# A change to a kernel

A Trainium2 kernel in raw Bass. Each change is traced through the code before it is run; then its result is given, and at the end why.

## The inputs

From the reference program:

~~~python
kernel_name = 'mk_seq_preln_d1_jaxref_r4_f7f46e'
_drawn_inputs = setup_inputs
def setup_inputs(seed: int=0):
    np.random.seed(seed)
    _w = jnp.asarray
    def _L0_attn_setup():
        import jax, jax.numpy as jnp
        import numpy as np
        B, S, D, N = (16, 512, 256, 16)
        key = jax.random.key(seed)
        ks = jax.random.split(key, 8)
        sc = lambda d: 1.0 / np.sqrt(d)
        return {'x': jax.random.normal(ks[0], (B, S, D), jnp.float32), 'WA': jax.random.normal(ks[1], (N, D), jnp.float32) * sc(D), 'WB': jax.random.normal(ks[2], (N, D), jnp.float32) * sc(D), 'WC': jax.random.normal(ks[3], (D, N), jnp.float32) * sc(N), 'WD': jax.random.normal(ks[4], (D, D), jnp.float32) * sc(D), 'bD': jax.random.normal(ks[5], (D,), jnp.float32) * 0.01, 'Wg': jax.random.normal(ks[6], (D, D), jnp.float32) * sc(D), 'bg': jax.random.normal(ks[7], (D,), jnp.float32) * 0.01}
    _L0_attn_in = _L0_attn_setup()
    def _L0_ffn_setup():
        import jax, jax.numpy as jnp
        import numpy as np
        B, S, H = (2, 512, 256)
        E, K, F_EXP, F_SHARED = (16, 2, 128, 256)
        key = jax.random.key(seed)
        ks = jax.random.split(key, 9)
        sc = 1.0 / np.sqrt(H)
        scf = 1.0 / np.sqrt(F_EXP)
        scfs = 1.0 / np.sqrt(F_SHARED)
        return {'x': jax.random.normal(ks[0], (B, S, H), dtype=jnp.float32), 'router_w': jax.random.normal(ks[1], (H, E), dtype=jnp.float32) * sc, 'gate_w': jax.random.normal(ks[2], (E, H, F_EXP), dtype=jnp.float32) * sc, 'up_w': jax.random.normal(ks[3], (E, H, F_EXP), dtype=jnp.float32) * sc, 'down_w': jax.random.normal(ks[4], (E, F_EXP, H), dtype=jnp.float32) * scf, 'shared_gate_w': jax.random.normal(ks[5], (H, F_SHARED), dtype=jnp.float32) * sc, 'shared_up_w': jax.random.normal(ks[6], (H, F_SHARED), dtype=jnp.float32) * sc, 'shared_down_w': jax.random.normal(ks[7], (F_SHARED, H), dtype=jnp.float32) * scfs}
    _L0_ffn_in = _L0_ffn_setup()
    _d = {'L0_attn_x': _L0_attn_in['x'], 'L0_attn_WA': _L0_attn_in['WA'], 'L0_attn_WB': _L0_attn_in['WB'], 'L0_attn_WC': _L0_attn_in['WC'], 'L0_attn_WD': _L0_attn_in['WD'], 'L0_attn_bD': _L0_attn_in['bD'], 'L0_attn_Wg': _L0_attn_in['Wg'], 'L0_attn_bg': _L0_attn_in['bg'], 'L0_ffn_router_w': _L0_ffn_in['router_w'], 'L0_ffn_gate_w': _L0_ffn_in['gate_w'], 'L0_ffn_up_w': _L0_ffn_in['up_w'], 'L0_ffn_down_w': _L0_ffn_in['down_w'], 'L0_ffn_shared_gate_w': _L0_ffn_in['shared_gate_w'], 'L0_ffn_shared_up_w': _L0_ffn_in['shared_up_w'], 'L0_ffn_shared_down_w': _L0_ffn_in['shared_down_w']}
    _x0 = _d['L0_attn_x']
    _d['L0_attn_x'] = jax.random.normal(jax.random.fold_in(jax.random.key(seed), 1), (16, 512, 256), dtype=_x0.dtype)
    del _x0
    return _d
def setup_inputs(seed=0):
    import zlib
    import numpy as np
    out = dict(_drawn_inputs(seed))
    spreads = {}
    factors = {'L0_attn_bD': 7.758, 'L0_attn_bg': 8.0}
    for name, (base, spread) in spreads.items():
        noise = np.random.default_rng([zlib.crc32(name.encode()), seed]).standard_normal(out[name].shape)
        drawn = base * np.exp(spread * noise) if base else spread * noise
        out[name] = jnp.asarray(drawn.astype(out[name].dtype))
    for name, factor in factors.items():
        out[name] = (out[name] * factor).astype(out[name].dtype)
    return out
~~~

## The kernel

This version passes the check below. Parts that the changes do not touch are left out, as marked.

~~~python
from contextlib import ExitStack
import concourse.bass as bass
from concourse import mybir
ALU = mybir.AluOpType
ACT = mybir.ActivationFunctionType
AX_X = mybir.AxisListType.X
F32 = mybir.dt.float32
F32R = mybir.dt.float32r
BF16 = mybir.dt.bfloat16
I32 = mybir.dt.int32
U32 = mybir.dt.uint32
P = 128
EPS = 1e-5
RSQRT_SEED = 1597463007.0
def preln_gated_scan_and_routed_experts(nc, x, wa_t, wb_t, wc_t, wgd_t, bias, router_w, gate_w, up_w, down_w,
                                        shared_gu, shared_down, out):
    B, S, D = x.shape
    N = wa_t.shape[1]
    E = router_w.shape[1]
    F = gate_w.shape[2]
    TOP = 2
    T = B * S
    KC = D // P
    J = S // P
    REGION = T + P
    ROWS = E // 2 * REGION
    HALF = 2 * (-(-(T // P + E - 1) // 8) * 4)
    PAIRS = HALF
    TILES = 2 * PAIRS
    GU = KC * 2 * F
    NOWHERE = 2 ** 30
    W = 16
    SLOTS = 4
    RING = 8
# ... lines 35 to 37 left out
    best_rows = nc.dram_tensor("best_rows", (ROWS, META1), F32, kind="Internal").ap()
    second_rows = nc.dram_tensor("second_rows", (ROWS, ROW - H2), F32, kind="Internal").ap()
    sums = nc.dram_tensor("sums", (ROWS, D), F32, kind="Internal").ap()
    x_blocks = x.rearrange("b (j p) d -> p b j d", p=P)
    out_rows = out.rearrange("b s d -> (b s) d")
    with ExitStack() as ctx:
        def sb(name, shape, dt=F32):
            return ctx.enter_context(nc.sbuf_tensor(name, shape, dt))
        def psum(name, shape, dt=F32):
            return ctx.enter_context(nc.psum_tensor(name, shape, dt))
        def sem(name):
            return ctx.enter_context(nc.semaphore(name))
        ring = sb("ring", [P, SLOTS * J, ROW])
# ... lines 51 to 69 left out
        wd_hi = sb("wd_hi", [P, E, D], F32R)
        part_a = ctx.enter_context(ExitStack())
        def sb_a(name, shape, dt=F32):
            return part_a.enter_context(nc.sbuf_tensor(name, shape, dt))
        raw_w = sb_a("raw_w", [P, E, GU])
        raw_down = sb_a("raw_down", [P, E, D])
# ... lines 76 to 116 left out
        def staged(b, size, at=0):
            return late[:, b * 4 * D + at:b * 4 * D + at + size]
# ... lines 119 to 126 left out
        w_lo = sb("w_lo", [P, E, GU], F32R)
        wd_lo = sb("wd_lo", [P, E, D], F32R)
        w_hi = sb("w_hi", [P, E, GU], F32R)
# ... lines 130 to 155 left out
        raw_down_in = sem("raw_down_in")
        w_hi_ready = sem("w_hi_ready")
        w_lo_ready = sem("w_lo_ready")
        wd_hi_ready = sem("wd_hi_ready")
        wd_lo_ready = sem("wd_lo_ready")
# ... lines 161 to 211 left out
        sent1 = [sem(f"sent1{i}") for i in range(4)]
# ... lines 213 to 233 left out
        NEWTON = 12
        EXPONENT = 2 ** 23
        PASSES = ((0, 0), (0, 1), (1, 0))
        gate_bank, up_bank, shared_out, c_bank = (dn, dn), (cb, gu), (dn, cb), (gu, cb)
        block = ctx.enter_context(nc.Block())
        def wait_apart(eng, semaphore, value):
            eng.wait_ge(semaphore, value)
            eng.nop(nofuse=True)
        def known(s, least):
            return not isinstance(s, int) or s >= least
        def half_steps(eng, half):
            for s in range(-1, 4):
                half(s, s % 4, s // 4)
            with eng.Fori(1, B // 4 - 1) as i:
                for m in range(4):
                    half(4 * i + m, m, i)
            for s in range(B - 4, B + 1):
                half(s, s % 4, s // 4)
        def has_front(s):
            return not isinstance(s, int) or s + 1 < B
        def has_back(s):
            return not isinstance(s, int) or 0 <= s < B
        def gu_bank(p):
            return zv[p][:].rearrange("q (h w) -> q h w", h=2)
        @block.sync
        def _(sp):
            def load_x(b, m, n):
                if known(b, SLOTS):
                    wait_apart(sp, xc_ready, 2 * (b - SLOTS) + 2)
                sp.dma_start(xs[:, J * m:J * m + J, :], x_blocks[:, b, :, :]).then_inc(x_in[m], W)
            def load_expert(e):
                gate_up = raw_w[:, bass.ds(e, 1), :].rearrange("q e (c g f) -> q e c g f", c=KC, g=2)[:, 0]
                sp.dma_start(gate_up[:, :, 0, :], gate_w[e].rearrange("(c q) f -> q c f", q=P)).then_inc(raw_w_in, W)
                sp.dma_start(gate_up[:, :, 1, :], up_w[e].rearrange("(c q) f -> q c f", q=P)).then_inc(raw_w_in, W)
                sp.dma_start(raw_down[:, bass.ds(e, 1), :], down_w[e][:, None, :]).then_inc(raw_down_in, W)
            load_x(0, 0, 0)
            sp.dma_start(raw_wgd.rearrange("q (c n) -> q c n", c=KC), wgd_t.rearrange("(c q) n -> q c n", q=P)).then_inc(
# ... lines 271 to 287 left out
            def fill(rows, at, end, semaphore):
                regions = rows.rearrange("(g r) d -> r g d", r=REGION)
                nowhere = fill_rows[:, None, at:end].to_broadcast([P, E // 2, end - at])
                sp.dma_start(regions[0:P], nowhere).then_inc(semaphore, W)
                sp.dma_start(regions[REGION - P:REGION], nowhere).then_inc(semaphore, W)
# ... lines 293 to 302 left out
            for e in range(B - 4, B):
                load_expert(e)
            fill(sums, 0, D, sums_filled)
            wait_apart(sp, tab_ready, 2)
            for m in range(SLOTS):
                wait_apart(sp, sent0[m], W * J * B // SLOTS)
                wait_apart(sp, sent1[m], W * J * B // SLOTS)
            regs = [sp.alloc_register(f"row_reg{m}") for m in range(8)]
            def starts_of(first):
                sp.load(regs, starts[0:1, bass.ds(first, 8)])
                return [sp.snap(r, min_val=0, max_val=ROWS - P) for r in regs]
            def load_best(q, r, at):
                for h in range(2):
                    sp.dma_start(ring[:, 2 * r + h, 0:META1], best_rows[bass.ds(at[h], P), :]).then_inc(rows_in[r], W)
            def load_second(q, r, at):
                for h in range(2):
                    sp.dma_start(ring[:, 2 * r + h, H2:ROW], second_rows[bass.ds(at[h], P), :]).then_inc(rows_in[r], W)
            def load_sums(q, r, at):
                for h in range(2):
                    sp.dma_start(ring[:, 2 * r + h, 0:D], sums[bass.ds(at[h], P), :]).then_inc(sums_in[r], W)
            for i in range(2):
                at = starts_of(8 * i)
                for m in range(4):
                    load_best(4 * i + m, 4 * i + m, at[2 * m:2 * m + 2])
            with sp.Fori(1, HALF // 16) as i:
                for g in range(2):
                    at = starts_of(16 * i + 8 * g)
                    for m in range(4):
                        wait_apart(sp, by_sent[4 * g + m], 2 * W * i)
                        load_best(8 * i + 4 * g + m, 4 * g + m, at[2 * m:2 * m + 2])
            n = HALF // 16
            for g in range(2):
                at = starts_of(P + 8 * g)
                for m in range(4):
                    wait_apart(sp, by_sent[4 * g + m], 2 * W * n)
                    load_second(8 * n + 4 * g + m, 4 * g + m, at[2 * m:2 * m + 2])
            for g in range(2):
                at = starts_of(P + 8 * g)
# ... lines 341 to 352 left out
        def _(pe):
            def transposes(bank, at, src, sem_, n=1):
                for k, s in enumerate(src):
                    last = pe.transpose(bank[:, at + P * k:at + P * k + P], s, ident[:])
                last.then_inc(sem_, n)
            def three_passes(dst, lhs, rhs, depth=KC):
                steps = [(a, b, c) for a, b in PASSES for c in range(depth)]
                for m, (a, b, c) in enumerate(steps):
                    last = pe.matmul(dst, lhs(a, c), rhs(b, c), start=m == 0, stop=m == len(steps) - 1)
                return last
            def shared_down_of(k, j):
                if j == 0:
                    pe.wait_ge(innerT_ready, 2 * k + 2)
                at = (j % 2) * D
                three_passes(shared_out[j // 2][:, at:at + D], lambda a, c: innerT[a][:, c, j * P:(j + 1) * P],
                             lambda b, c: wshd[b][:, c, :]).then_inc(dn_done, 1)
            def front_transposes(b, g):
                pe.wait_ge(xn_ready, J * b + 2 * g + 2)
                transposes(tr[g], 0, [xn[:, 2 * g + h, c * P:(c + 1) * P] for h in range(2) for c in range(KC)], t1_done)
            def half(s, m, n):
# ... lines 373 to 377 left out
                def gates(g):
                    if g:
                        pe.wait_ge(gate_ready, 2 * f + 1)
                    elif known(f, 1):
                        pe.wait_ge(gate_ready, 2 * f)
                    projected(zv[0], 0, g).then_inc(z_done, 1)
                def less_dx(g):
                    if g:
                        pe.wait_ge(gated_ready, 2 * f + 1)
                    elif known(f, 1):
                        pe.wait_ge(gated_ready, 2 * f)
                    projected(zv[1], D, g)
                def projected(bank, at, g):
                    two = bank[:].rearrange("q (j d) -> q j d", j=2)
                    pe.matmul(two, ones[:], bias_parts[:, None, at:at + D].to_broadcast([P, 2, D]), start=True, stop=False)
                    for h in range(2):
                        rows = slice((2 * g + h) * P, (2 * g + h + 1) * P)
                        for a, b in PASSES:
                            for c in range(KC):
                                end = pe.matmul(two[:, h], xT[a][:, c, rows], wgd[b][:, c, at:at + D], start=False,
                                                stop=at == 0 and h == 1 and (a, b, c) == (1, 0, KC - 1))
                    return end
# ... lines 400 to 415 left out
                def ranks_of(b):
                    pe.wait_ge(chosen_ready, b + 1)
                    ranks = misc[:, 0:J * TOP * E].rearrange("q (j k e) -> q j k e", j=J, k=TOP)
                    pe.matmul(ranks, earlier[:], chosen[:], start=True, stop=False)
                    for j in range(J - 1):
                        pe.matmul(ranks[:, j + 1:J], ones[:], chosen[:, j:j + 1].to_broadcast([P, J - 1 - j, TOP, E]),
                                  start=False, stop=False)
                    for j in range(J):
                        last = pe.matmul(ranks, ones[:], chosen_sum[:, j:j + 1].to_broadcast([P, J, TOP, E]),
                                         start=False, stop=j == J - 1)
                    last.then_inc(rank_done, 1)
                def shared_gate(c):
                    if c:
                        pe.wait_ge(silu_ready, 2 * k + 1)
                    elif known(k, 1):
                        pe.wait_ge(shared_added, 2 * k - 1)
                    three_passes(gate_bank[c][:], lambda a, i: wsh[a][:, i, c * P:(c + 1) * P],
                                 lambda b, i: h2T[b][:, i, :]).then_inc(gate_done, 1)
                def shared_up(c):
                    if front:
                        pe.wait_ge(c_ready, 2 * f + 2 - c)
                    elif c:
                        pe.wait_ge(inner_ready, 2 * k)
                    else:
                        pe.wait_ge(shared_added, 2 * k)
                    three_passes(up_bank[c][:], lambda a, i: wsh[a][:, i, D + c * P:D + (c + 1) * P],
                                 lambda b, i: h2T[b][:, i, :]).then_inc(up_done, 1)
                def back_transposes(g):
                    pe.wait_ge(h2_ready, J * k + 2 * g + 2)
                    if not front:
                        pe.wait_ge(h2T_ready, 2 * k + g - 1)
                    transposes(tr[g], 0, [ring[:, J * m + 2 * g + h, H2 + c * P:H2 + (c + 1) * P]
                                          for h in range(2) for c in range(KC)], t2_done)
# ... lines 449 to 524 left out
            for c in range(4, 8):
                last = pe.matmul(zv[0][:, (c - 4) * P:(c - 3) * P], table_cols[:, c:c + 1].to_broadcast([P, P]), ident[:],
                                 start=True, stop=True)
            last.then_inc(count_done, 1)
            gate_up_w = [w.rearrange("q e w -> q (e w)") for w in (w_hi[:], w_lo[:])]
            down_parts = [w.rearrange("q e d -> q (e d)") for w in (wd_hi[:], wd_lo[:])]
            btr, bgu, bth, bdn = (tr[0], tr[1]), (zv[0], zv[1]), (cb, misc), (gu, dn)
            regs = [pe.alloc_register(f"weight_reg{k}") for k in range(12)]
            def rows_transposed(q, r, n):
                p = r % 2
                pe.wait_ge(rows_in[r], 2 * W * (n + 1))
                if known(q, 2):
                    pe.wait_ge(bx_lo, q - 1)
                transposes(btr[p], 0, [ring[:, 2 * r + h, H2 + c * P:H2 + (c + 1) * P]
                                       for h in range(2) for c in range(KC)], bt_done)
            def gate_up(q, p, at):
                pe.wait_ge(bx_lo, q + 1)
                if known(q, 2):
                    pe.wait_ge(binner, q - 1)
                for h in range(2):
                    last = three_passes(bgu[p][:, h * 2 * F:(h + 1) * 2 * F],
                                        lambda a, c: bx[a][:, p, (h * KC + c) * P:(h * KC + c + 1) * P],
                                        lambda b, c: gate_up_w[b][:, bass.ds(at[h] * 2 + c * 2 * F, 2 * F)])
                last.then_inc(bgu_done, 1)
            def inner_turned(q, p):
                pe.wait_ge(binner, q + 1)
                if known(q, 2):
                    pe.wait_ge(bh_ready, q - 1)
                transposes(bth[p], 0, [b_inner[:, p, h * F:(h + 1) * F] for h in range(2)], bth_done)
            def down(q, p, at):
                pe.wait_ge(bh_ready, q + 1)
                if known(q, 2):
                    pe.wait_ge(by_ready, q - 1)
                for h in range(2):
                    last = three_passes(bdn[p][:, h * D:(h + 1) * D], lambda a, c: b_innerT[a][:, p, h * P:(h + 1) * P],
                                        lambda b, c: down_parts[b][:, bass.ds(at[h], D)], depth=1)
                last.then_inc(bdn_done, 1)
            def eight_pairs(i, last=False):
                for g in range(2):
                    first = isinstance(i, int) and i == 0 and g == 0
# ... lines 565 to 568 left out
                    for m in range(4):
# ... lines 570 to 576 left out
                        if first and m == 0:
                            pe.wait_ge(w_lo_ready, E // 2)
                            pe.wait_ge(wd_lo_ready, E // 4)
                        gate_up(q, m % 2, at[here:here + 2])
                        if known(q, 2):
# ... lines 582 to 593 left out
        def _(act):
            def normalise(dst, src, col, done):
                act.activation(dst, src, ACT.Identity, scale=rstd[:, col:col + 1],
                               bias=shift[:, col:col + 1]).then_inc(done, 1)
            def turned_out(dst, bank, g, done):
                act.activation(dst[:, :, g * 2 * P:(g + 1) * 2 * P].rearrange("q c (h t) -> q h c t", h=2),
                               bank[:].rearrange("q (h c t) -> q h c t", h=2, c=KC), ACT.Copy).then_inc(done, 1)
            def inner_hi(k, c):
                act.wait_ge(inner_ready, 2 * k + c + 1)
                if known(k, 1):
                    act.wait_ge(dn_done, J * k)
                act.activation(innerT[0][:, c, :], act_s[:, c, :], ACT.Copy).then_inc(innerT_hi, 1)
            def half(s, m, n):
                f, k = s + 1, s
# ... lines 608 to 610 left out
                pairs_split = 0
                def expert_hi(count):
                    nonlocal pairs_split
                    if last_back:
                        for e in range(pairs_split, pairs_split + count):
                            act.activation(w_hi[:, 2 * e:2 * e + 2, :], raw_w[:, 2 * e:2 * e + 2, :], ACT.Copy).then_inc(
                                w_hi_ready, 1)
                        pairs_split += count
                def gates_out(g):
                    act.wait_ge(z_done, 2 * f + g + 1)
                    if known(f, 1) or g:
                        act.wait_ge(x1_ready, 2 * f + g)
                    act.activation(gate_t[:], zv[0][:].rearrange("q (j d) -> q j d", j=2), ACT.Tanh,
                                   scale=0.5).then_inc(gate_ready, 1)
                def c_out(g):
                    act.wait_ge(c_done, 2 * f + g + 1)
                    if known(f, 1) or g:
                        act.wait_ge(x1_ready, 2 * f + g)
                    act.activation(x_c[:], c_bank[g][:].rearrange("q (j d) -> q j d", j=2), ACT.Copy).then_inc(c_ready, 1)
                def silu_out(c):
                    act.wait_ge(gate_done, 2 * k + c + 1)
                    if known(k, 1):
                        act.wait_ge(innerT_ready, 2 * k + c - 1)
                    act.activation(act_s[:, c, :], gate_bank[c][:], ACT.Silu).then_inc(silu_ready, 1)
                def h2(j):
                    row = ring[:, J * m + j, :]
                    normalise(row[:, H2:META1], row[:, 0:D], j, h2_ready)
                def states_out(q):
                    act.activation(state_parts[q:q + N, :], states[:], ACT.Copy).then_inc(states_hi, 1)
                def xn_of(j):
                    if xn_next:
                        normalise(xn[:, j, :], xs[:, J * ((m + 2) % 4) + j, :], J + j, xn_ready)
# ... lines 643 to 680 left out
                if back:
                    if known(k, 1):
                        act.wait_ge(up_done, 2 * k)
                    for g in range(2):
                        act.wait_ge(t2_done, 2 * k + g + 1)
                        turned_out(h2T[0], tr[g], g, h2T_hi)
                expert_hi(2)
                if front:
                    c_out(1)
                if back:
                    silu_out(0)
                if xn_next:
                    act.wait_ge(c_done, 2 * f + 2)
                    for g in range(2):
                        act.wait_ge(t1_done, 2 * (s + 2) + g + 1)
                        turned_out(xT[0], tr[g], g, xT_hi)
                if back:
                    act.wait_ge(below_ready, 2 * k + 2)
                    if known(k, 1):
                        act.wait_ge(probs_ready, k)
                    act.activation(under[:], below[:], ACT.Tanh, scale=0.5).then_inc(under_ready, 1)
                    inner_hi(k, 0)
                    silu_out(1)
                expert_hi(4)
            act.wait_ge(attn_w_in, W * 9)
            act.wait_ge(stage_zeroed, 4)
            act.activation(wab[0][:], raw_wab.rearrange("q (c n) -> q c n", c=KC), ACT.Copy).then_inc(attn_hi, 1)
            wgd_in = raw_wgd.rearrange("q (c n) -> q c n", c=KC)
            act.activation(wgd[0][:, :, 0:D], wgd_in[:, :, 0:D], ACT.Copy).then_inc(attn_hi, 1)
            act.activation(wgd[0][:, :, D:2 * D], wgd_in[:, :, D:2 * D], ACT.Copy, scale=-1.0).then_inc(attn_hi, 1)
            act.activation(wc_hi, raw_wc, ACT.Copy).then_inc(attn_hi, 1)
            act.activation(wc_parts[0:64, :], raw_wc[0:64, :], ACT.Copy).then_inc(attn_hi, 1)
            act.activation(state_parts[:], zeros, ACT.Copy).then_inc(attn_hi, 1)
            act.wait_ge(newton, NEWTON)
            act.wait_ge(x_in[0], W)
# ... lines 716 to 721 left out
            act.wait_ge(attn_hi, 6)
            act.wait_ge(attn_lo, 4)
            act.activation(wsh[0][:], raw_wsh.rearrange("q (c n) -> q c n", c=KC), ACT.Copy).then_inc(ffn_hi, 1)
            act.activation(wshd[0][:], raw_wshd.rearrange("q (c n) -> q c n", c=KC), ACT.Copy).then_inc(ffn_hi, 1)
            act.activation(wrt[:, :, 0:E], raw_wrt.rearrange("q (c n) -> q c n", c=KC), ACT.Copy).then_inc(ffn_hi, 1)
            half_steps(act, half)
            act.wait_ge(raw_down_in, W * E)
            for e in range(0, E, 4):
                act.activation(wd_hi[:, e:e + 4, :], raw_down[:, e:e + 4, :], ACT.Copy).then_inc(wd_hi_ready, 1)
            def inner_turned_out(q, p):
                act.wait_ge(bth_done, q + 1)
                if known(q, 2):
                    act.wait_ge(bdn_done, q - 1)
                act.activation(b_innerT[0][:, p, :], (cb, misc)[p][:, 0:2 * F], ACT.Copy).then_inc(bh_hi, 1)
            def pair(q, p, last=False):
                if not last:
                    act.wait_ge(bt_done, q + 2)
                    if known(q, 1):
                        act.wait_ge(bgu_done, q)
                    act.activation(bx[0][:, 1 - p, :], tr[1 - p][:], ACT.Copy).then_inc(bx_hi, 1)
                if known(q, 1):
                    inner_turned_out(q - 1, 1 - p)
# ... lines 744 to 748 left out
            act.wait_ge(bt_done, 1)
            act.activation(bx[0][:, 0, :], tr[0][:], ACT.Copy).then_inc(bx_hi, 1)
            for q in range(4):
                pair(q, q % 2)
# ... lines 753 to 759 left out
        def _(dve):
# ... lines 761 to 766 left out
            def ln1_stats(b, m, n, j):
                if j == 0:
                    dve.wait_ge(x_in[m], W * (n + 1))
                if known(b, 1):
                    wait_apart(dve, ln1_moments, J * b - J + j + 1)
                dve.bn_stats(raw1[:, j, :], xs[:, J * m + j, :]).then_inc(ln1_raw, 1)
            def ln1_means(b, p, j):
                wait_apart(dve, ln1_raw, J * b + j + 1)
                dve.bn_aggr(moments[:, p, J + j, :], raw1[:, j, :]).then_inc(ln1_moments, 1)
# ... lines 776 to 821 left out
            def steps_to_table(s, at, end):
                if isinstance(s, int) and s == B:
                    for m in range(at, end):
                        if m == 0:
                            dve.wait_ge(count_done, 1)
                        else:
                            dve.wait_ge(tab_step, m)
                        table_steps[m]().then_inc(tab_step, 1)
            def turned_rest(dst, bank, g):
                at = slice(g * 2 * P, (g + 1) * 2 * P)
                return dve.tensor_tensor(dst[1][:, :, at].rearrange("q c (h t) -> q h c t", h=2),
                                         bank[:].rearrange("q (h c t) -> q h c t", h=2, c=KC),
                                         dst[0][:, :, at].rearrange("q c (h t) -> q h c t", h=2).bitcast(F32), ALU.subtract)
            def half(s, m, n):
# ... lines 836 to 842 left out
                def y_gated(g):
                    dve.wait_ge(c_done, 2 * f + g + 1)
                    dve.wait_ge(gate_ready, 2 * f + g + 1)
                    dve.scalar_tensor_tensor(gate_t[:], gate_t[:], -1.0, zv[1][:].rearrange("q (j d) -> q j d", j=2),
                                             ALU.add, ALU.mult).then_inc(gated_ready, 1)
                def y_sum(g):
                    dve.wait_ge(gated_ready, 2 * f + g + 1)
                    dve.wait_ge(xc_ready, 2 * f + g + 1)
                    if g == 0 and known(f, SLOTS):
                        dve.wait_ge(sent0[mf], W * J * nf)
                        dve.wait_ge(sent1[mf], W * J * nf)
                    at = J * mf + 2 * g
                    dve.scalar_tensor_tensor(ring[:, at:at + 2, 0:D], gate_t[:], 0.5, x_c[:],
                                             ALU.mult, ALU.add).then_inc(x1_ready, 1)
                def y_stats(j):
                    dve.wait_ge(x1_ready, 2 * f + j // 2 + 1)
                    if known(f, 1):
                        wait_apart(dve, ln2_moments, J * f - J + j + 1)
                    dve.bn_stats(raw2[:, j, :], ring[:, J * mf + j, 0:D]).then_inc(ln2_raw, 1)
                def y_means(j):
                    wait_apart(dve, ln2_raw, J * f + j + 1)
                    dve.bn_aggr(moments[:, 1 - p, j, :], raw2[:, j, :]).then_inc(ln2_moments, 1)
                def gated_inner(b, c):
                    dve.wait_ge(silu_ready, 2 * b + c + 1)
                    dve.wait_ge(up_done, 2 * b + c + 1)
                    dve.tensor_tensor(act_s[:, c, :], up_bank[c][:], act_s[:, c, :], ALU.mult).then_inc(inner_ready, 1)
                def add_shared(g):
                    dve.wait_ge(dn_done, J * (k - 1) + 2 * g + 2)
                    two = ring[:, J * mt + 2 * g:J * mt + 2 * g + 2, 0:D]
                    dve.tensor_tensor(two, two, shared_out[g][:].rearrange("q (j d) -> q j d", j=2),
                                      ALU.add).then_inc(shared_added, 1)
                def stats(j):
                    if stats_next:
                        ln1_stats(s + 3, (m + 3) % 4, n + (m >= 1), j)
                def means(j):
                    if stats_next:
                        ln1_means(s + 3, 1 - p, j)
                def places(b):
                    dve.wait_ge(rank_done, b + 1)
                    dve.tensor_tensor(place[:], misc[:, 0:J * TOP * E].rearrange("q (j k e) -> q j k e", j=J, k=TOP),
                                      direction[:], ALU.mult).then_inc(rank_out, 1)
                def places_from_base(b):
                    dve.wait_ge(rank_out, b + 1)
                    dve.tensor_tensor(place[:], place[:], first_place[:], ALU.add).then_inc(place_ready, 1)
                def count(b):
                    dve.tensor_tensor(chosen_sum[:], chosen_sum[:], chosen[:], ALU.add).then_inc(sum_ready, 1)
                def places_chosen(b):
                    dve.wait_ge(place_ready, b + 1)
                    dve.tensor_tensor(placed[:], chosen[:], place[:], ALU.mult).then_inc(placed_ready, 1)
                def slots(b, r):
                    dve.wait_ge(placed_ready, b + 1)
                    if known(b, 2):
                        dve.wait_ge(sent0[(r + 2) % 4], W * J * ((b - 2) // 4 + 1) if isinstance(b, int)
                                    else W * J * (n + (r == 2)))
                    with nc.allow_low_precision(reason="one integer below 2 ** 24 and zeros"):
                        dve.tensor_reduce(slot0[:, r % 2, :], placed[:, :, 0, :], AX_X, ALU.add).then_inc(slots_ready, 1)
                        dve.tensor_reduce(ring[:, J * r:J * r + J, META0].bitcast(I32), placed[:, :, 1, :], AX_X,
                                          ALU.add).then_inc(slots_ready, 1)
                def odds_reciprocal(b):
                    dve.wait_ge(prob_step, 5 * b + 1)
                    dve.reciprocal(odds[:], odds[:]).then_inc(prob_step, 1)
                def odds_of(b):
                    dve.wait_ge(prob_step, 5 * b + 2)
                    dve.scalar_tensor_tensor(odds[:], under[:], 1.0, odds[:], ALU.add, ALU.mult).then_inc(prob_step, 1)
                def odds_total(b):
                    dve.wait_ge(prob_step, 5 * b + 3)
                    dve.tensor_reduce(odds_sum[:], odds[:, :, 0:E], AX_X, ALU.add).then_inc(prob_step, 1)
                def best_weight(b, r):
                    dve.wait_ge(prob_step, 5 * b + 4)
                    dve.reciprocal(ring[:, J * r:J * r + J, META0 + 1], odds_sum[:]).then_inc(prob_step, 1)
                def next_newton(i):
                    if front:
                        newton_op(s + 3, 1 - p, i)
                def expert_lo(count):
                    nonlocal pairs_split
                    for e in range(pairs_split, pairs_split + count):
                        dve.wait_ge(w_hi_ready, e + 1)
                        dve.tensor_tensor(w_lo[:, 2 * e:2 * e + 2, :], raw_w[:, 2 * e:2 * e + 2, :],
                                          w_hi[:, 2 * e:2 * e + 2, :].bitcast(F32), ALU.subtract).then_inc(w_lo_ready, 1)
                    pairs_split += count
                pairs_split = 0
                if isinstance(s, int) and s == -1:
                    dve.wait_ge(ln1_moments, 2 * J)
                    dve.wait_ge(xn_ready, J)
                    for i in range(NEWTON):
                        newton_op(1, 1, i)
                if back:
# ... lines 930 to 943 left out
                if front:
                    dve.wait_ge(decay_ready, f + 1)
                    dve.tensor_tensor_scan(states[:], states[:], misc[32:32 + N, :], 0.0,
                                           ALU.mult, ALU.add).then_inc(scanned, 1)
                if tail:
                    best_weight(k - 1, mt)
                stats(2)
                stats(3)
                means(0)
                means(1)
                if front:
                    dve.wait_ge(states_hi, 2 * f + 1)
                    dve.tensor_tensor(state_parts[32:32 + N, :], states[:], state_parts[0:N, :].bitcast(F32),
                                      ALU.subtract).then_inc(states_ready, 1)
                means(2)
                means(3)
# ... lines 960 to 970 left out
                if tail:
                    add_shared(0)
                if front:
                    y_sum(0)
                if tail:
                    add_shared(1)
                if back:
                    for g in range(2):
                        dve.wait_ge(h2T_hi, 2 * k + g + 1)
                        turned_rest(h2T, tr[g], g).then_inc(h2T_ready, 1)
                if front:
                    y_stats(0)
                    y_stats(1)
                    y_means(0)
                    y_means(1)
                if front:
                    y_gated(1)
                if last_back:
                    expert_lo(2)
                if back:
                    dve.wait_ge(router_done, k + 1)
                    both = misc[:, 0:J * 2 * E].rearrange("q (j a e) -> q j e a", a=2, e=E)
                    dve.tensor_reduce(logits[:], both, AX_X, ALU.add).then_inc(logits_ready, 1)
                if back:
                    wait_apart(dve, logits_ready, k + 1)
# ... lines 996 to 1006 left out
                if back:
                    if known(k, 1):
                        dve.wait_ge(under_ready, k)
                    dve.tensor_tensor(below[:, :, 0:E], logits[:], best[:, :, 0:1].to_broadcast([P, J, E]),
                                      ALU.subtract).then_inc(below_ready, 1)
                    dve.tensor_tensor(below[:, :, E], best[:, :, 1], best[:, :, 0], ALU.subtract).then_inc(below_ready, 1)
                if front:
                    y_means(2)
# ... lines 1015 to 1024 left out
                        dve.wait_ge(h2_ready, J * k + J)
                    if xn_next:
                        dve.wait_ge(xn_ready, J * (s + 3))
                    if stats_next:
                        dve.wait_ge(ln1_moments, J * (s + 3) + J)
                    dve.wait_ge(ln2_moments, J * f + J)
                next_newton(0)
                next_newton(1)
                if xn_next:
                    dve.wait_ge(xT_hi, 2 * (s + 2) + 1)
                    turned_rest(xT, tr[0], 0).then_inc(xT_ready, 1)
                next_newton(2)
                next_newton(3)
# ... lines 1038 to 1048 left out
                if last_back:
                    places(k)
                    count(k)
                    places_from_base(k)
                    places_chosen(k)
                    slots(k, m)
                    expert_lo(4)
                steps_to_table(s, 0, 22)
            wait_apart(dve, moments_set, 1)
            def first_stats(b):
                for j in range(J):
                    ln1_stats(b, b, 0, j)
                for j in range(J):
                    ln1_means(b, b, j)
# ... lines 1063 to 1070 left out
            def bias_link(ins):
                nonlocal bias_ops
                bias_ops += 1
                ins.then_inc(bias_step, 1)
                dve.wait_ge(bias_step, bias_ops)
# ... lines 1076 to 1085 left out
            dve.tensor_tensor(wab[1][:], raw_wab.rearrange("q (c n) -> q c n", c=KC), wab[0][:].bitcast(F32),
                              ALU.subtract).then_inc(attn_lo, 1)
            wgd_in = raw_wgd.rearrange("q (c n) -> q c n", c=KC)
            dve.tensor_tensor(wgd[1][:, :, 0:D], wgd_in[:, :, 0:D], wgd[0][:, :, 0:D].bitcast(F32),
                              ALU.subtract).then_inc(attn_lo, 1)
            dve.scalar_tensor_tensor(wgd[1][:, :, D:2 * D], wgd_in[:, :, D:2 * D], -1.0, wgd[0][:, :, D:2 * D].bitcast(F32),
                                     ALU.mult, ALU.subtract).then_inc(attn_lo, 1)
            dve.tensor_tensor(wc_parts[64:96, :], raw_wc[64:96, :], wc_hi[64:96, :].bitcast(F32),
                              ALU.subtract).then_inc(attn_lo, 1)
            for g in range(2):
                dve.wait_ge(xT_hi, g + 1)
                turned_rest(xT, tr[g], g).then_inc(xT_ready, 1)
            first_stats(1)
            dve.wait_ge(const_ready, 1)
            half_steps(dve, half)
            dve.wait_ge(count_done, 2)
            rows_of = misc[0:1, :].rearrange("q (a k t) -> q a k t", a=2, k=TOP)
            dve.tensor_copy(starts[:], misc[0:1, 0:TOP * P]).then_inc(tab_ready, 1)
            dve.tensor_copy(weights_at[:].rearrange("q (k t) -> q k t", k=TOP), rows_of[:, 1, :, 0:HALF]).then_inc(tab_ready, 1)
            for e in range(0, E, 4):
                dve.wait_ge(wd_hi_ready, e // 4 + 1)
                dve.tensor_tensor(wd_lo[:, e:e + 4, :], raw_down[:, e:e + 4, :], wd_hi[:, e:e + 4, :].bitcast(F32),
                                  ALU.subtract).then_inc(wd_lo_ready, 1)
            def rows_rest(p):
                dve.tensor_tensor(bx[1][:, p, :], tr[p][:], bx[0][:, p, :].bitcast(F32), ALU.subtract).then_inc(bx_lo, 1)
            def inner_rest(q, p):
                dve.wait_ge(bh_hi, q + 1)
                dve.tensor_tensor(b_innerT[1][:, p, :], (cb, misc)[p][:, 0:2 * F], b_innerT[0][:, p, :].bitcast(F32),
                                  ALU.subtract).then_inc(bh_ready, 1)
            def results_out(q, r, n, second):
                dve.wait_ge(bdn_done, q + 1)
                if known(n, 1):
                    dve.wait_ge(by_sent[r], 2 * W * n)
                if second:
                    dve.wait_ge(sums_in[r], 2 * W * (n - HALF // 16 + 1))
                at = (META1 if second else META0) + 1
                for h in range(2):
                    row = ring[:, 2 * r + h, :]
                    ins = dve.scalar_tensor_tensor(y[:, r, h, :], (gu, dn)[r % 2][:, h * D:(h + 1) * D], row[:, at:at + 1],
                                                   row[:, 0:D], ALU.mult, ALU.add)
                ins.then_inc(by_ready, 1)
            def pair(q, r, n, second, last=False):
                p = r % 2
                if not last:
# ... lines 1130 to 1138 left out
                if known(q, 2):
                    results_out(q - 2, (r + 6) % 8, n if r >= 2 else n - 1, second)
            dve.wait_ge(w_lo_ready, E // 2)
            dve.wait_ge(count_done, 3)
            dve.tensor_scalar(repeated[:], zv[0][:, TOP * P:2 * TOP * P], tile_no[:], None, ALU.mult).then_inc(repeat_step, 1)
# ... lines 1144 to 1166 left out
        def _(pool):
            steps = 0
            def link(ins):
                nonlocal steps
                steps += 1
                ins.then_inc(const_step, 1)
                wait_apart(pool, const_step, steps)
# ... lines 1174 to 1204 left out
            for (hi, lo), raw in ((wsh, raw_wsh), (wshd, raw_wshd)):
                pool.tensor_tensor(lo[:], raw.rearrange("q (c n) -> q c n", c=KC), hi[:].bitcast(F32),
                                   ALU.subtract).then_inc(ffn_lo, 1)
            pool.tensor_tensor(wrt[:, :, E:2 * E], raw_wrt.rearrange("q (c n) -> q c n", c=KC), wrt[:, :, 0:E].bitcast(F32),
                               ALU.subtract).then_inc(ffn_lo, 1)
            def half(s, m, n):
                f, k = s + 1, s
                mf, mt = (m + 1) % 4, (m + 3) % 4
                front, back, tail = has_front(s), has_back(s), known(s, 1)
                def x_plus_c(g):
                    wait_apart(pool, c_ready, 2 * f + g + 1)
                    pool.tensor_tensor(x_c[:], xs[:, J * mf + 2 * g:J * mf + 2 * g + 2, :], x_c[:],
                                       ALU.add).then_inc(xc_ready, 1)
                def inner_lo(b, c):
                    wait_apart(pool, innerT_hi, 2 * b + c + 1)
                    pool.tensor_tensor(innerT[1][:, c, :], act_s[:, c, :], innerT[0][:, c, :].bitcast(F32),
                                       ALU.subtract).then_inc(innerT_ready, 1)
                def send_second(j):
                    pool.indirect_dma_start(
                        out=second_rows, out_offset=bass.IndirectOffsetOnAxis(
                            ap=ring[:, J * mt + j, META0:META0 + 1].bitcast(I32), axis=0),
                        in_=ring[:, J * mt + j, H2:ROW], in_offset=None).then_inc(sent1[mt], W)
                def send_best(j):
                    pool.indirect_dma_start(
                        out=best_rows, out_offset=bass.IndirectOffsetOnAxis(ap=slot0[:, mt % 2, j:j + 1], axis=0),
                        in_=ring[:, J * mt + j, 0:META1], in_offset=None).then_inc(sent0[mt], W)
                def second_weight(b, r):
                    wait_apart(pool, prob_step, 5 * b + 5)
                    pool.tensor_tensor(ring[:, J * r:J * r + J, META1 + 1], odds[:, :, E],
                                       ring[:, J * r:J * r + J, META0 + 1], ALU.mult).then_inc(probs_ready, 1)
# ... lines 1235 to 1239 left out
                if tail:
                    wait_apart(pool, slots_ready, 2 * k)
                    wait_apart(pool, probs_ready, k)
                    wait_apart(pool, id_ready, k)
                    wait_apart(pool, h2_ready, J * k)
                    if isinstance(s, int) and s == 1:
                        wait_apart(pool, filled, 4 * W)
                    for j in range(J):
                        send_second(j)
                if front:
                    x_plus_c(1)
                if tail:
                    wait_apart(pool, shared_added, 2 * k - 1)
                    send_best(0)
                    send_best(1)
                    wait_apart(pool, shared_added, 2 * k)
                    send_best(2)
                    send_best(3)
                if back:
                    if known(k, SLOTS):
                        wait_apart(pool, sent1[m], W * J * n)
                    if known(k, 1):
                        wait_apart(pool, result_row_ready, k)
                    pool.tensor_copy(ring[:, J * m:J * m + J, META1].bitcast(I32), result_row[:]).then_inc(id_ready, 1)
                    wait_apart(pool, id_ready, k + 1)
# ... lines 1265 to 1271 left out
            def targets(q, r, n, at, second):
                wait_apart(pool, rows_in[r], 2 * W * (n + 1))
                if known(n, 1):
                    wait_apart(pool, by_sent[r], 2 * W * n)
                pool.tensor_tensor(target[:, r, :], ring[:, 2 * r:2 * r + 2, META1 if second else META0].bitcast(I32),
                                   repeats[:, int(second), bass.ds(at, 2)], ALU.add).then_inc(target_ready, 1)
            def send_pair(q, r, second):
                wait_apart(pool, target_ready, q + 1)
                wait_apart(pool, by_ready, q + 1)
                rows, size = (out_rows, T) if second else (sums, ROWS)
                for h in range(2):
                    pool.indirect_dma_start(
                        out=rows, out_offset=bass.IndirectOffsetOnAxis(ap=target[:, r, h:h + 1], axis=0),
                        in_=y[:, r, h, :], in_offset=None, bounds_check=size - 1,
                        oob_is_err=False).then_inc(by_sent[r], W)
            wait_apart(pool, repeat_step, 3)
            def eight_pairs(i, first, second):
                for r in range(8):
                    for ahead in range(r + (r > 0), min(r + 2, 8)):
                        targets(8 * i + ahead, ahead, i, 16 * (i - first) + 2 * ahead, second)
                    send_pair(8 * i + r, r, second)
# ... lines 1293 to 1298 left out
def kernel(**inputs):
# ... lines 1300 to 1320 left out
    for name, v in laid.items():
        v = _np.ascontiguousarray(v)
        arrays[f"in_{name}"] = v
        args.append(nc.dram_tensor(f"in_{name}", v.shape, _mybir.dt.from_np(v.dtype), kind="ExternalInput").ap())
    args.append(nc.dram_tensor("out_0", laid["x"].shape, _mybir.dt.float32, kind="ExternalOutput").ap())
# ... lines 1326 to 1329 left out
~~~

## The check

Each version is built for the chip and then run in the instruction-level simulator with its race detector on. The run must end, and the outputs must be finite and agree with the reference within bounds. A version can fail by a data race, a semaphore race, a deadlock, NaN or inf, wrong values, a read of memory that it has not written, or a refusal by the build. The simulator fills memory that was never written with NaN and refuses most reads of bytes that still belong to an earlier tile.

## Change 1, to the kernel above

~~~diff
--- before.py
+++ after.py
@@ -306,7 +306,8 @@
             wait_apart(sp, tab_ready, 2)
             for m in range(SLOTS):
                 wait_apart(sp, sent0[m], W * J * B // SLOTS)
-                wait_apart(sp, sent1[m], W * J * B // SLOTS)
+                if m < SLOTS - 1:
+                    wait_apart(sp, sent1[m], W * J * B // SLOTS)
             regs = [sp.alloc_register(f"row_reg{m}") for m in range(8)]
             def starts_of(first):
                 sp.load(regs, starts[0:1, bass.ds(first, 8)])
@@ -323,6 +324,8 @@
             for i in range(2):
                 at = starts_of(8 * i)
                 for m in range(4):
+                    if 4 * i + m == RING - RING // SLOTS:
+                        wait_apart(sp, sent1[SLOTS - 1], W * J * B // SLOTS)
                     load_best(4 * i + m, 4 * i + m, at[2 * m:2 * m + 2])
             with sp.Fori(1, HALF // 16) as i:
                 for g in range(2):
@@ -616,6 +619,12 @@
                             act.activation(w_hi[:, 2 * e:2 * e + 2, :], raw_w[:, 2 * e:2 * e + 2, :], ACT.Copy).then_inc(
                                 w_hi_ready, 1)
                         pairs_split += count
+                def down_hi():
+                    if isinstance(s, int) and B - 3 <= s < B - 1:
+                        if s == B - 3:
+                            act.wait_ge(raw_down_in, W * E)
+                        for e in range((s - B + 3) * E // 2, (s - B + 4) * E // 2, 4):
+                            act.activation(wd_hi[:, e:e + 4, :], raw_down[:, e:e + 4, :], ACT.Copy).then_inc(wd_hi_ready, 1)
                 def gates_out(g):
                     act.wait_ge(z_done, 2 * f + g + 1)
                     if known(f, 1) or g:
@@ -684,9 +693,10 @@
                     for g in range(2):
                         act.wait_ge(t2_done, 2 * k + g + 1)
                         turned_out(h2T[0], tr[g], g, h2T_hi)
-                expert_hi(2)
+                expert_hi(4)
                 if front:
                     c_out(1)
+                down_hi()
                 if back:
                     silu_out(0)
                 if xn_next:
@@ -701,7 +711,7 @@
                     act.activation(under[:], below[:], ACT.Tanh, scale=0.5).then_inc(under_ready, 1)
                     inner_hi(k, 0)
                     silu_out(1)
-                expert_hi(4)
+                expert_hi(2)
             act.wait_ge(attn_w_in, W * 9)
             act.wait_ge(stage_zeroed, 4)
             act.activation(wab[0][:], raw_wab.rearrange("q (c n) -> q c n", c=KC), ACT.Copy).then_inc(attn_hi, 1)
@@ -725,9 +735,6 @@
             act.activation(wshd[0][:], raw_wshd.rearrange("q (c n) -> q c n", c=KC), ACT.Copy).then_inc(ffn_hi, 1)
             act.activation(wrt[:, :, 0:E], raw_wrt.rearrange("q (c n) -> q c n", c=KC), ACT.Copy).then_inc(ffn_hi, 1)
             half_steps(act, half)
-            act.wait_ge(raw_down_in, W * E)
-            for e in range(0, E, 4):
-                act.activation(wd_hi[:, e:e + 4, :], raw_down[:, e:e + 4, :], ACT.Copy).then_inc(wd_hi_ready, 1)
             def inner_turned_out(q, p):
                 act.wait_ge(bth_done, q + 1)
                 if known(q, 2):
@@ -920,6 +927,12 @@
                         dve.tensor_tensor(w_lo[:, 2 * e:2 * e + 2, :], raw_w[:, 2 * e:2 * e + 2, :],
                                           w_hi[:, 2 * e:2 * e + 2, :].bitcast(F32), ALU.subtract).then_inc(w_lo_ready, 1)
                     pairs_split += count
+                def down_lo():
+                    if isinstance(s, int) and B - 3 <= s < B - 1:
+                        for e in range((s - B + 3) * E // 2, (s - B + 4) * E // 2, 4):
+                            dve.wait_ge(wd_hi_ready, e // 4 + 1)
+                            dve.tensor_tensor(wd_lo[:, e:e + 4, :], raw_down[:, e:e + 4, :], wd_hi[:, e:e + 4, :].bitcast(F32),
+                                              ALU.subtract).then_inc(wd_lo_ready, 1)
                 pairs_split = 0
                 if isinstance(s, int) and s == -1:
                     dve.wait_ge(ln1_moments, 2 * J)
@@ -947,6 +960,7 @@
                                            ALU.mult, ALU.add).then_inc(scanned, 1)
                 if tail:
                     best_weight(k - 1, mt)
+                steps_to_table(s, 0, 18)
                 stats(2)
                 stats(3)
                 means(0)
@@ -974,6 +988,8 @@
                     y_sum(0)
                 if tail:
                     add_shared(1)
+                if last_back:
+                    expert_lo(1)
                 if back:
                     for g in range(2):
                         dve.wait_ge(h2T_hi, 2 * k + g + 1)
@@ -986,7 +1002,7 @@
                 if front:
                     y_gated(1)
                 if last_back:
-                    expert_lo(2)
+                    expert_lo(1)
                 if back:
                     dve.wait_ge(router_done, k + 1)
                     both = misc[:, 0:J * 2 * E].rearrange("q (j a e) -> q j e a", a=2, e=E)
@@ -1028,6 +1044,9 @@
                     if stats_next:
                         dve.wait_ge(ln1_moments, J * (s + 3) + J)
                     dve.wait_ge(ln2_moments, J * f + J)
+                down_lo()
+                if last_back:
+                    expert_lo(1)
                 next_newton(0)
                 next_newton(1)
                 if xn_next:
@@ -1052,8 +1071,9 @@
                     places_from_base(k)
                     places_chosen(k)
                     slots(k, m)
-                    expert_lo(4)
-                steps_to_table(s, 0, 22)
+                    expert_lo(2)
+                if last:
+                    steps_to_table(s, 18, 22)
             wait_apart(dve, moments_set, 1)
             def first_stats(b):
                 for j in range(J):
@@ -1102,10 +1122,9 @@
             rows_of = misc[0:1, :].rearrange("q (a k t) -> q a k t", a=2, k=TOP)
             dve.tensor_copy(starts[:], misc[0:1, 0:TOP * P]).then_inc(tab_ready, 1)
             dve.tensor_copy(weights_at[:].rearrange("q (k t) -> q k t", k=TOP), rows_of[:, 1, :, 0:HALF]).then_inc(tab_ready, 1)
-            for e in range(0, E, 4):
-                dve.wait_ge(wd_hi_ready, e // 4 + 1)
-                dve.tensor_tensor(wd_lo[:, e:e + 4, :], raw_down[:, e:e + 4, :], wd_hi[:, e:e + 4, :].bitcast(F32),
-                                  ALU.subtract).then_inc(wd_lo_ready, 1)
+            dve.wait_ge(w_hi_ready, E // 2)
+            dve.tensor_tensor(w_lo[:, E - 2:E, :], raw_w[:, E - 2:E, :], w_hi[:, E - 2:E, :].bitcast(F32),
+                              ALU.subtract).then_inc(w_lo_ready, 1)
             def rows_rest(p):
                 dve.tensor_tensor(bx[1][:, p, :], tr[p][:], bx[0][:, p, :].bitcast(F32), ALU.subtract).then_inc(bx_lo, 1)
             def inner_rest(q, p):
@@ -1211,6 +1230,7 @@
                 f, k = s + 1, s
                 mf, mt = (m + 1) % 4, (m + 3) % 4
                 front, back, tail = has_front(s), has_back(s), known(s, 1)
+                last = isinstance(s, int) and s == B
                 def x_plus_c(g):
                     wait_apart(pool, c_ready, 2 * f + g + 1)
                     pool.tensor_tensor(x_c[:], xs[:, J * mf + 2 * g:J * mf + 2 * g + 2, :], x_c[:],
@@ -1244,7 +1264,7 @@
                     wait_apart(pool, h2_ready, J * k)
                     if isinstance(s, int) and s == 1:
                         wait_apart(pool, filled, 4 * W)
-                    for j in range(J):
+                    for j in range(2 if last else J):
                         send_second(j)
                 if front:
                     x_plus_c(1)
@@ -1255,6 +1275,9 @@
                     wait_apart(pool, shared_added, 2 * k)
                     send_best(2)
                     send_best(3)
+                if last:
+                    send_second(2)
+                    send_second(3)
                 if back:
                     if known(k, SLOTS):
                         wait_apart(pool, sent1[m], W * J * n)
~~~

### Trace

1. The diff in order.
- SP table wait: `sent1[m]` is awaited only for m = 0, 1, 2 before the registers are loaded.
- SP first loads: a wait on `sent1[SLOTS - 1]` is added before one `load_best`.
- ACT: new `down_hi()` writes `wd_hi` from `raw_down`; `expert_hi` counts change from 2 then 4 to 4 then 2; the `wd_hi` loop after the halves goes, with its `raw_down_in` wait.
- DVE: new `down_lo()` writes `wd_lo`; visible `expert_lo` calls become 1, 1, 1, 2; table steps split into 0..18 and 18..22; the `wd_lo` loop becomes one `w_lo` subtraction for the last pair.
- Pool: `last` is defined; at s = 16 two second sends move behind the best sends.

2. Constants: B=16, J=4, E=16, T=8192, HALF = 2·(⌈79/8⌉·4) = 80, RING=8, SLOTS=4. `half_steps` runs s = -1..3, then 4..11 in `Fori(1, 3)`, then 12..16 as ints. `has_front` is false from s=15; `has_back` is false at s=16.

3. SP ring reuse. At s=16, m=0 and mt=3, so the last sends read ring rows 12..15. `load_best` with r writes rows 2r and 2r+1, columns 0:META1. Does any load overwrite a row whose second send is still in flight? Rows 12..15 are r=6 and 7. The added test fires at 4·i+m == 8-2 = 6, that is i=1, m=2, just before r=6. Loads r=0..5 touch rows 0..11, covered by `sent1[0..2]`. The value is 16·4·16//4 = 256, and slot 3 serves b=3, 7, 11, 15 with four DMAs of 16 each: 256. The full total is awaited; the Trainium skill (DMA page) warns that a lower count can be filled by another DMA in flight on the same semaphore. Closed by `if 4 * i + m == RING - RING // SLOTS`.

4. DRAM. `load_best` reads `best_rows`, for which all four `sent0` waits remain. `load_second` reads `second_rows` only after the loop, and SP has by then passed the `sent1[3]` wait in its own stream. No early read.

5. Pool at s=16. Order: wait `slots_ready` 32, `probs_ready` 16, `id_ready` 16, `h2_ready` 64; sends second 0 and 1; `shared_added` 31; best 0, 1; `shared_added` 32; best 2, 3; second 2, 3. The moved sends run after the same waits. They read META0 and H2:ROW, while `add_shared` writes only 0:D. `last` is an int test, false inside Fori. At s=16 `back` is false, so nothing later in that half writes META1. Four increments per block are kept.

6. Down weights on ACT. s=13: `range(0*16//2, 1*16//2, 4)` gives e=0, 4. s=14 gives 8, 12. Four groups, `wd_hi_ready` 1..4, as before. The `raw_down_in` wait for 256 stands at s=13, ahead of all of them. Can it be met? SP issues the last `load_expert(12..15)` after its x loads; the latest, b=15, needs `xc_ready` ≥ 2·11+2 = 24, produced by f=11 at s=10. Nothing between them in the printed lines needs s=13. No cycle.

7. Down weights on DVE. `down_lo` at s=13 waits `wd_hi_ready` 1 and 2. ACT reaches `down_hi` after `c_out(1)`, which needs `c_done` 2f+2 and `x1_ready` 2f+1; DVE's own `y_gated(1)` already waited `c_done` 2f+2, and `y_sum(0)` is earlier in DVE's half. ACT thus needs nothing that DVE issues later. `wd_lo_ready` reaches 4 = E//4, which PE awaits.

8. Does writing `wd_lo` already at s=13 and s=14 hit live memory? The allocation order is `raw_w`, `raw_down` in `part_a`, and later `w_lo` and `wd_lo` with the same sizes, 32 KiB and 16 KiB; the lines that close `part_a` are left out. If they overlay, each subtraction replaces its own `raw_down` block after ACT has read it (`wd_hi_ready`). `wd_hi` is allocated before `part_a` and so shares nothing with it. No printed line shows another overlay.

9. Expert weights. The passing code prints 2+4 on both engines against eight pairs, so two pairs per engine lie in left-out lines. ACT now: hidden 2, then 4, then 2 = 8. DVE: hidden 2 plus 1+1+1+2 = 7, pairs 0..6; the tail block does `E - 2:E`, pair 7, after `w_hi_ready` 8. Total of `w_lo_ready`: 8 = E//2. Each pair is covered once.

10. Deadlock at s=15 from `expert_lo(1)` placed before `turned_rest`? If the hidden two come first, it needs `w_hi_ready` 3, which ACT gives after both `turned_out(h2T[0], ...)`. These need `t2_done` 31 and 32. PE, with `front` false, waits `h2T_ready` ≥ 2·15+g-1 = 29 and 30; k=14 leaves 30. So neither transpose waits for this half's `turned_rest`. Closed by `pe.wait_ge(h2T_ready, 2 * k + g - 1)`.

11. The other pairs. Up to six are high-split by the mid-half call; the DVE calls before the final one reach at most pair 4. The last `expert_lo(2)` takes pairs 5 and 6; pair 6 needs ACT's closing `expert_hi(2)`, in the place where the old `expert_lo(4)` needed more. Pairs 4 and 5 of `w_hi` are now written earlier; front work ended at s=14, but the overlays of that memory are left out.

12. Table steps. At s=16 steps 0..17 now precede `add_shared`. Step 0 waits `count_done` 1. Can PE post it without `add_shared`? Printed `shared_down_of` waits only `innerT_ready` 32, fed by ACT and Pool from inner products, and shows no wait on this block's `shared_added`. The count's own lines are left out; its bank and waits cannot be checked. Prior `best_weight` is issued before the steps, so Pool's `prob_step` wait is satisfied. Step 18 waits `tab_step` 18, so the chain is intact through 22.

13. The name `last` in DVE's half: the diff defines it for Pool only. DVE's definitions sit in left-out lines; the printed lines neither define nor deny it.

14. Removed waits on ACT: `raw_down_in` guarded only `raw_down`, and moved with its reader. The first phase-two ACT instruction still waits `bt_done` 1. New operands are SBUF tensors in forms already legal for ACT and DVE.

15. Weighing: all counts agree, the ring reuse is closed, and no cycle appears in the printed lines. The riskiest new access is `load_best` into rows 12..15 beside the late second sends, closed by the moved `sent1[SLOTS - 1]` wait. Residual risk is the left-out count on PE, memory overlays and `last`. The forecast is a pass.

Verdict before the run: it passes the check (chance of passing: 79 in 100).

### Result

The version passed the check. It also gave the right result on a Trainium2 chip.

## Why change 1 passed

A near version failed with a data race:

~~~text
RaceCondition: Single-core race (core 0)
WRITE(ring) without proper synchronization with prior op READ(ring) that updates sent13 to 240, but this WRITE only waited on sent13 >= 224. The current op is SDMA packets on HWDGE queue of SP (qSPDynamicHW) engines 0,1,2,3,4,5,6,7,8,9,10,11,12,13,14,15 (#96 on engine 0).
Prior Instruction I-10038 :  PL DMACopy out=[dt.float32@second_rows_set:[[260, 66560], [1, 260]]] in=[dt.float32@ring_set+7540:[[8320, 128], [1, 260]], dt.int32@ring_set+7536:[[8320, 128], [1, 1]], R[Pool_last_index_10036]] queue=qPoolDynamic mode=Copy oob_is_err=True cce_op=AluOpType.bypass single_packet=False ant_dge_precooked=False  update:S[sent13]+=16
[cut]
~~~

From that version to this one:

~~~diff
--- before.py
+++ after.py
@@ -307,4 +307,6 @@
             for m in range(SLOTS):
                 wait_apart(sp, sent0[m], W * J * B // SLOTS)
+                if m < SLOTS - 1:
+                    wait_apart(sp, sent1[m], W * J * B // SLOTS)
             regs = [sp.alloc_register(f"row_reg{m}") for m in range(8)]
             def starts_of(first):
@@ -323,4 +325,6 @@
                 at = starts_of(8 * i)
                 for m in range(4):
+                    if 4 * i + m == RING - RING // SLOTS:
+                        wait_apart(sp, sent1[SLOTS - 1], W * J * B // SLOTS)
                     load_best(4 * i + m, 4 * i + m, at[2 * m:2 * m + 2])
             with sp.Fori(1, HALF // 16) as i:
@@ -331,6 +335,4 @@
                         load_best(8 * i + 4 * g + m, 4 * g + m, at[2 * m:2 * m + 2])
             n = HALF // 16
-            for m in range(SLOTS):
-                wait_apart(sp, sent1[m], W * J * B // SLOTS)
             for g in range(2):
                 at = starts_of(P + 8 * g)
~~~

The riskiest spot is the reuse of `ring` by SP's first loads. At s = 16, mt = 3, Pool's `send_second(j)` reads `ring[:, J * mt + j, H2:ROW]`, rows 12 to 15, and two of those sends now come last, after the best sends. `load_best` with r = 6 and 7 writes `ring[:, 2 * r + h, 0:META1]`, the same rows, and its columns include the second sends' data from H2 on.

The line that keeps it right is `wait_apart(sp, sent1[SLOTS - 1], W * J * B // SLOTS)`, placed where `4 * i + m` is 6; the total is 16·4·16//4 = 256. Rows 0 to 11 are covered by the `sent1[m]` waits for m below 3.

The near version had no `sent1` wait before these loads; its four stood after the Fori loop. Its message shows a SP write of `ring` against a read by I-10038, a Pool DMA into `second_rows` that brings `sent13` to 240, while the write had only waited on 224. With 16 per DMA, 240 is the fifteenth of sixteen, likely `send_second(2)` of the last block. The message names the count that was not awaited, and the Trainium skill's DMA page gives the cure used here: the issuing engine waits for an earlier DMA's full semaphore count before it issues a DMA that depends on it.

The trace in hindsight. The forecast was right. Step 3 decided it: r = 6 and 7 meet rows 12 to 15, and the wait for 256 precedes them. Step 4 rightly kept the `second_rows` loads behind the same wait, which the near version had only after the loop. Steps 8 and 11 (overlays), 9 (two pairs inferred per engine in left-out lines), 12 (the count's lines on PE) and 13 (`last` on DVE) rested on left-out lines; the simulator pass settles them for the checker, and the correct chip result is consistent with it.

To carry over. When late DMA sends are moved behind others and a wait for them is narrowed or delayed, map each reused ring slot to the rows those sends still read, and check that their full semaphore total is awaited before the first load into those rows.
